# A change to a kernel

A Trainium2 kernel in raw Bass. Each change is traced through the code before it is run; then its result is given, and at the end why.

## The inputs

From the reference program:

~~~python
kernel_name = 'mk_cond_resid_d2_seqx_r8_0d1b16'
~~~

The reference program's inputs, by name, type and shape:

~~~text
x: float32 [8, 128, 512]
itok_Bx16_0_63: int32 [8, 16]
itok_B_207_1644: int32 [8]
itok_B_0_7: int32 [8]
L0_cond_Wq: float32 [4096, 512]
L0_cond_Wk: float32 [1024, 512]
L0_cond_Wv: float32 [1024, 512]
L0_cond_Wo: float32 [512, 4096]
L0_cond_q_norm_w: float32 [128]
L0_cond_k_norm_w: float32 [128]
L0_cond_k_cache: float32 [64, 32, 8, 128]
L0_cond_v_cache: float32 [64, 32, 8, 128]
L1_cond_W: float32 [512, 512]
L1_cond_Wr: float32 [8, 512]
L1_cond_A: float32 [8, 16, 512]
L1_cond_B: float32 [8, 512, 16]
~~~

## The kernel

This version passes the check below. Parts that the changes do not touch are left out, as marked.

~~~python
from contextlib import ExitStack
import numpy as np
import concourse.bass as bass
from concourse import mybir
F32 = mybir.dt.float32
F32R = mybir.dt.float32r
BF16 = mybir.dt.bfloat16
I32 = mybir.dt.int32
U32 = mybir.dt.uint32
ALU = mybir.AluOpType
ACT = mybir.ActivationFunctionType
AX_X = mybir.AxisListType.X
P = 128
B = 8
S = 128
HID = 512
D = 128
HALF = D // 2
HK = 8
REP = 4
PAGES, PSIZE, NPP = 64, 32, 16
L = PSIZE * NPP
KEYS = L + S
KT = KEYS // P
CT = L // P
KH = KEYS // 2
KC = HID // P
QW = REP * D
WW = QW + 2 * D
NH = REP + 1
# ... lines 31 to 35 left out
HB = B // 2
SCALE = 1.0 / float(np.sqrt(D))
NORM_EPS = 1e-6
# ... lines 39 to 43 left out
C_IDENT = C_INVF + HALF
# ... lines 45 to 49 left out
I_LEN = I_BLOCK + B * CT
I_LANG = I_LEN + B
I_END = I_LANG + B
TWO_PI = 2.0 * np.pi
TWO_PI_A = round(TWO_PI * 2**12) / 2**12
TWO_PI_B = float(np.float32(TWO_PI - TWO_PI_A))
PI_BELOW = 3.1415925
UNITS = ["Q", "O", "T0", "T1", "Y", "T2", "QT", "KTC", "KV", "KTN", "T3", "TN"]
NU = len(UNITS)
NBANK = 4
SPLITS = KC + 2
# ... lines 61 to 72 stand in the diff
WARM = 20
TURN_X = {(B - 1, "QT"): 3, (B - 1, "KTC"): 4, (B - 1, "KTN"): 5}
SECOND = {(G - 2, "Q"): (0, 0), (G - 2, "KV"): (0, 1), (G - 1, "Q"): (1, 0), (G - 1, "KV"): (1, 1)}
def attention_lora(nc, xT, x, wqkv, wo, kv, normw, kpos, consts, ints, w1, wB, out):
    with ExitStack() as ctx:
        def sb(name, shape, dt=F32):
            return ctx.enter_context(nc.sbuf_tensor(name, shape, dt))
        def sem(name):
            return ctx.enter_context(nc.semaphore(name))
        xt_hi, xt_lo = sb("xt_hi", [P, 2, KC * S], F32R), sb("xt_lo", [P, 2, KC * S], F32R)
        w_raw = sb("w_raw", [P, RING, WP])
        w_hi, w_lo = sb("w_hi", [P, 2, KC * WW], F32R), sb("w_lo", [P, 2, KC * WW], F32R)
        wo_raw = sb("wo_raw", [P, RING, OP])
        wo_hi, wo_lo = sb("wo_hi", [P, 2, REP * HID], F32R), sb("wo_lo", [P, 2, REP * HID], F32R)
        xsplit = nc.dram_tensor("xsplit", (B, P, 2, KC * S), F32).ap()
        kv_raw = sb("kv_raw", [P, 2, CT, 2 * D])
        y = sb("y", [P, B, HID])
        mask = sb("mask", [P, B, KEYS], BF16)
        cos = sb("cos", [P, B, HALF])
        sin = sb("sin", [P, B, D])
        cst = sb("cst", [P, C_END])
        cin = sb("cin", [P, I_END], I32)
        nw = sb("nw", [P, NH, D])
        raw = sb("raw", [P, 2, WW])
        wr = sb("wr", [P, NH, D])
        u = sb("u", [P, NH, D])
        rot = sb("rot", [P, NH, D])
        m2 = sb("m2", [P, NH, D])
# ... lines 101 to 109 left out
        sumsq = sb("sumsq", [P, NH])
        meansq = sb("meansq", [P, NH])
        rstd = sb("rstd", [P, NH])
        mhalf = sb("mhalf", [P, NH])
# ... lines 114 to 132 left out
        def head_weights(h):
            return (w_hi[:, h % 2, :].rearrange("p (k n) -> p k n", k=KC),
                    w_lo[:, h % 2, :].rearrange("p (k n) -> p k n", k=KC))
        def split_cols(g):
            if 2 <= g < HB:
                return w_hi[:, 1, (g + 2) * KC * S:(g + 3) * KC * S], w_lo[:, 1, (g + 2) * KC * S:(g + 3) * KC * S]
            return xt_hi[:, g % 2, :], xt_lo[:, g % 2, :]
        def xt_tile(part, g, k):
            return split_cols(g)[part][:, k * S:(k + 1) * S]
        def final_x(b):
            if b < 2:
                return wo_hi[:, 0, (b + 1) * HID:(b + 2) * HID], wo_lo[:, 0, (b + 1) * HID:(b + 2) * HID]
            if b < 6:
                return w_hi[:, 1, b * KC * S:(b + 1) * KC * S], w_lo[:, 1, b * KC * S:(b + 1) * KC * S]
            return xt_hi[:, b % 2, :], xt_lo[:, b % 2, :]
        def w_piece(n):
            return slice(n % B * (WP if n < (HK - 1) * B else WP1), (n % B + 1) * (WP if n < (HK - 1) * B else WP1))
        def wo_piece(n):
            return slice(n % B * OP, (n % B + 1) * OP)
        def first_w(k):
            return (wr, u, rot, m2)[k][:].rearrange("p h d -> p (h d)")[:, 0:QW]
        first_kv = w_raw[:].rearrange("p r n -> p (r n)")[:, 0:KC * 2 * D].rearrange("p (k n) -> p k n", k=KC)
        first_wo = y[:, HB:B, :].rearrange("p b h -> p (b h)")
# ... lines 156 to 162 stand in the diff
        s_wraw = [sem(f"w_piece{n}_landed") for n in range(RING)]
        s_woraw = [sem(f"wo_piece{n}_landed") for n in range(RING)]
        s_xkept = [sem("split_x_even_kept"), sem("split_x_odd_kept")]
        s_xback = [sem("split_x_even_back"), sem("split_x_odd_back")]
        s_kv = [sem("kv0_landed"), sem("kv1_landed")]
        pe_q, pe_kv, pe_qt, pe_ktc, pe_ktn = sem("pe_q"), sem("pe_kv"), sem("pe_qt"), sem("pe_ktc"), sem("pe_ktn")
        pe_s, pe_t, pe_tn, pe_o, pe_y = sem("pe_s"), sem("pe_t"), sem("pe_tn"), sem("pe_o"), sem("pe_y")
        pe_xt, pe_ar, pe_half, pe_ht, pe_out = sem("pe_xt"), sem("pe_ar"), sem("pe_half"), sem("pe_ht"), sem("pe_out")
        a_xhi, a_whi, a_wohi = sem("a_xhi"), sem("a_whi"), sem("a_wohi")
        a_sincos, a_exp, a_q, a_kv, a_sq = sem("a_sincos"), sem("a_exp"), sem("a_q"), sem("a_kv"), sem("a_sq")
        a_qt, a_ktc, a_ktn, a_pt, a_norm, a_o = sem("a_qt"), sem("a_ktc"), sem("a_ktn"), sem("a_pt"), sem("a_norm"), sem("a_o")
        a_vhi, a_table, a_h, a_ge, a_ht = sem("a_vhi"), sem("a_table"), sem("a_h"), sem("a_ge"), sem("a_ht")
        d_tab, d_xlo, d_wlo, d_wolo, d_rows = sem("d_tab"), sem("d_xlo"), sem("d_wlo"), sem("d_wolo"), sem("d_rows")
        d_mask, d_bias, d_ang, d_ss, d_u, d_m2 = sem("d_mask"), sem("d_bias"), sem("d_ang"), sem("d_ss"), sem("d_u"), sem("d_m2")
        d_qt, d_ktc, d_ktn, d_max, d_pt = sem("d_qt"), sem("d_ktc"), sem("d_ktn"), sem("d_max"), sem("d_pt")
        d_recip, d_olo, d_y = sem("d_recip"), sem("d_olo"), sem("d_y")
# ... lines 179 to 184 stand in the diff
        def wait(eng, s, g, per=1, nth=None):
            count = g * per + (per if nth is None else nth)
            if g >= 0:
                eng.wait_ge(s, count)
# ... lines 189 to 199 left out
        def turned(s, unit):
            return TURN_X.get((s - (G - B), unit))
        def wait_bank(pe, s, unit):
            n = UNITS.index(unit)
            while True:
# ... lines 205 to 210 left out
                if turned(s, UNITS[n]) is not None:
                    pe.wait_ge(d_xlo, B + turned(s, UNITS[n]) + 1)
# ... lines 213 to 236 left out
        def base_half(b, half):
            return (halves_bank(b, 1)[:, 0:HID - WLH], slice(WLH, HID)) if half else (halves_bank(b, 0)[:, 0:WLH], slice(0, WLH))
        def expert_bank(b):
            return halves_bank(b, 1)[:, HID - WLH:WLH]
        def result_bank(b):
# ... lines 242 to 259 stand in the diff
                for part in range(2):
                    sp.dma_start(xsplit[c, :, part, :], split_cols(c)[part].bitcast(F32)).then_inc(s_xkept[c % 2], 16)
            def fetch_x(g):
                sp.wait_ge(pe_kv, g - 1)
                if g < B + 2:
                    sp.wait_ge(s_xkept[g % 2], 32 * (B // 2))
                sp.dma_start(xt_hi[:, g % 2, :].bitcast(F32), xsplit[g % B, :, 0, :]).then_inc(s_xback[g % 2], 16)
                sp.dma_start(xt_lo[:, g % 2, :].bitcast(F32), xsplit[g % B, :, 1, :]).then_inc(s_xback[g % 2], 16)
            def natural_x(half):
                sp.wait_ge(d_xlo, (half + 1) * HB)
                for j in range(HB):
                    sp.dma_start(y[:, half * HB + j, :], x[half * HB + j]).then_inc(s_y[j], 16)
            def w_load(n):
                sp.wait_ge(d_wlo, SPLITS + max(0, n - RING + 1))
                src = wqkv[n // B + 1] if n < (HK - 1) * B else w1
                c = w_piece(n)
                sp.dma_start(w_raw[:, n % RING, 0:c.stop - c.start], src[:, c]).then_inc(s_wraw[n % RING], 16)
            def wo_load(n):
                if n == 0:
                    sp.wait_ge(d_mask, B)
                if n >= RING:
                    sp.wait_ge(d_wolo, REP + n - RING + 1)
                src = wo[n // B + 1] if n < (HK - 1) * B else wB
                sp.dma_start(wo_raw[:, n % RING, :], src[:, wo_piece(n)]).then_inc(s_woraw[n % RING], 16)
            def first_queries(k):
                sp.dma_start(first_w(k), w0[:, k, 0:QW]).then_inc(s_w0[k], 16)
# ... lines 286 to 299 stand in the diff
            keep_x(1)
            for s in range(G):
                if s == 0:
# ... lines 303 to 314 stand in the diff
                    natural_x(1)
                if s + 1 in WO_MID:
                    wo_load(WO_MID[s + 1])
                for n in WO_AT.get(s + 1, ()):
# ... lines 319 to 321 left out
            for b in range(B):
                sp.wait_ge(d_fin, b + 1)
                sp.dma_start(out[b], y[:, b, :]).then_inc(s_out, 16)
            sp.wait_ge(s_out, 16 * B)
        @block.gpsimd
        def _(pool):
            nc.gpsimd.memset(mhalf[:], -0.5).then_inc(p_init, 1)
            nc.gpsimd.memset(top[:], 0.0).then_inc(p_init, 1)
            def gather(g):
# ... lines 331 to 341 stand in the diff
            def inverse_norms(g):
                wait(pool, d_ss, g)
                if g == 1:
# ... lines 345 to 351 stand in the diff
                wait(pool, pe_ktn, g - 1)
                nc.gpsimd.tensor_tensor(rot[:].rearrange("p h (t d) -> p (h t) d", t=2),
                                        u[:].rearrange("p h (t d) -> p (h t) d", t=2),
                                        cos[:, g % B, :].unsqueeze(1).to_broadcast([P, 2 * NH, HALF]),
                                        ALU.mult).then_inc(p_m1, 1)
            def step(s):
                g1 = s + 1
                if has(g1):
                    inverse_norms(g1)
                    wait(pool, p_rstd, g1)
                    wait(pool, d_u, g1 - 1)
                    nc.gpsimd.tensor_tensor(wr[:], nw[:], rstd[:].unsqueeze(2).to_broadcast([P, NH, D]),
                                            ALU.mult).then_inc(p_wr, 1)
                    times_cosine(g1)
                    wait(pool, p_m1, g1 - 1)
                    wait(pool, d_m2, g1)
                    for a, c in ((0, HALF), (HALF, 0)):
                        nc.gpsimd.tensor_tensor(rot[:, :, a:a + HALF], rot[:, :, a:a + HALF],
                                                m2[:, :, c:c + HALF], ALU.add).then_inc(p_rot, 1)
                if has(s):
                    cached, new = kv_raw[:, s % 2, :, D:2 * D], raw[:, s % 2, QW + D:WW]
                    wait(pool, a_vhi, s, 2)
                    nc.gpsimd.tensor_tensor(v_lo[:, 0:CT, :], cached, v_hi[:, 0:CT, :].bitcast(F32), ALU.subtract).then_inc(p_v, 1)
                    nc.gpsimd.tensor_tensor(v_lo[:, CT, :], new, v_hi[:, CT, :].bitcast(F32), ALU.subtract).then_inc(p_v, 1)
                    if has(s + 2):
                        gather(s + 2)
                        gather_dma(s + 2)
# ... lines 379 to 402 stand in the diff
                    wait(act, pe_q, B * (h - 1) - 1)
                elif n % B == 1:
                    wait(act, pe_kv, B * (h - 1) - 1)
                elif n == B - 3:
# ... lines 407 to 411 left out
                nc.scalar.activation(w_hi[:, h % 2, c], w_raw[:, n % RING, 0:c.stop - c.start], ACT.Copy).then_inc(a_whi, 1)
            def wo_split(n):
# ... lines 414 to 417 left out
                nc.scalar.activation(wo_hi[:, h % 2, wo_piece(n)], wo_raw[:, n % RING, :], ACT.Copy).then_inc(a_wohi, 1)
            def first_wo_split(h):
                if h == 0:
                    act.wait_ge(s_wo0, 16)
                c = slice(h * HID, (h + 1) * HID)
                nc.scalar.activation(wo_hi[:, 0, c], first_wo[:, c], ACT.Copy).then_inc(a_wohi, 1)
            def expert_products(b):
# ... lines 425 to 430 left out
                elif b < B - 2:
                    act.wait_ge(d_base, 2 * b + 1)
                nc.scalar.activation(hflat[:, b * ER:(b + 1) * ER], expert_bank(b)[:, 0:ER], ACT.Copy).then_inc(a_h, 1)
            def sines():
                act.wait_ge(d_ang, 1)
                ang = ps[:, 0, 0:B * HALF].rearrange("p (b d) -> p b d", b=B)
                nc.scalar.activation(sin[:, :, 0:HALF], ang, ACT.Sin).then_inc(a_sincos, 1)
            def cosines():
                absang = ps[:, 1, 0:B * HALF].rearrange("p (b d) -> p b d", b=B)
                nc.scalar.activation(cos[:], absang, ACT.Sin, bias=halfpi[:, 0:1], scale=-1.0).then_inc(a_sincos, 1)
            def turn_x(s, unit):
                c = turned(s, unit)
                if c is not None:
                    act.wait_ge(pe_xt, c + 1)
                    nc.scalar.activation(final_x(c)[0], bank(unit), ACT.Copy).then_inc(a_xhi, 1)
            def final_turn(c):
# ... lines 447 to 451 left out
                nc.scalar.activation(final_x(c)[0], final_turn_bank(c), ACT.Copy).then_inc(a_xhi, 1)
            def queries(g):
                wait(act, pe_q, g)
                wait(act, d_u, g - 2)
                nc.scalar.activation(raw[:, g % 2, 0:QW], query_bank(g), ACT.Copy).then_inc(a_q, 1)
            def keys_values(g):
                wait(act, pe_kv, g)
                wait(act, p_v, g - 2, 2)
                nc.scalar.activation(raw[:, g % 2, QW:WW], keys_values_bank(g)[:, 0:2 * D], ACT.Copy).then_inc(a_kv, 1)
            def squares(g):
                wait(act, a_kv, g)
                wait(act, a_q, g)
                wait(act, d_m2, g - 1)
# ... lines 465 to 467 left out
                elif g == 1:
                    act.wait_ge(d_cos, 1)
                nc.scalar.activation((wr if g == 0 else u)[:].rearrange("p h d -> p (h d)"), raw[:, g % 2, 0:QW + D],
                                     ACT.Square).then_inc(a_sq, 1)
            def turned_queries(g):
                wait(act, pe_qt, g)
                nc.scalar.activation(qt_hi[:], bank("QT"), ACT.Copy).then_inc(a_qt, 1)
            def cached_keys(g):
                wait(act, pe_ktc, g)
                nc.scalar.activation(kt_hi[:, 0:L], bank("KTC"), ACT.Copy).then_inc(a_ktc, 1)
            def new_keys(g):
                wait(act, pe_ktn, g)
                nc.scalar.activation(kt_hi[:, L:KEYS], bank("KTN")[:, 0:S], ACT.Copy).then_inc(a_ktn, 1)
            def step(s):
                g1, g2 = s + 1, s + 2
# ... lines 483 to 486 left out
                def norm(h):
                    wait(act, d_recip, s, 4, h + 1)
                    nc.scalar.activation(ps[:, h, :], ps[:, h, :], ACT.Copy, scale=recip[:, s % 2, h:h + 1]).then_inc(a_norm, 1)
                def probs(h):
                    wait(act, pe_t, s, 4, h + 1)
                    nc.scalar.activation(pt_hi[:, 0:CT, h, :], bank(f"T{h}").rearrange("p (t q) -> p t q", t=CT),
                                         ACT.Copy).then_inc(a_pt, 1)
                if has(g1):
                    if s > 0:
# ... lines 496 to 503 stand in the diff
                    exps(1)
                    norm(1)
                if s == G:
                    expert_products(2)
                if has(g2):
                    queries(g2)
                if has(s) and s >= G - HB + 1:
                    final_turn(s - (G - HB + 1))
                if has(s):
                    if HB <= s + 3 < B:
                        split_x(s + 3)
                    exps(2)
                    norm(2)
                if has(s - 1):
                    wait(act, pe_o, s - 1)
                    wait(act, pe_y, s - 2)
                    nc.scalar.activation(o_hi[:], bank("O"), ACT.Copy).then_inc(a_o, 1)
                if has(s):
                    probs(0)
                    wait_kv(act, s)
                    wait(act, a_kv, s)
# ... lines 525 to 530 stand in the diff
                        w_split(W_MID[s])
                    if s in WO_MID:
# ... lines 533 to 542 stand in the diff
                for n in W_AT.get(s, ()):
                    w_split(n)
                if has(g1):
                    new_keys(g1)
                for n in WO_AT.get(s, ()):
                    wo_split(n)
                for unit in ("QT", "KTC", "KV", "KTN"):
                    turn_x(s, unit)
                if has(s):
# ... lines 552 to 557 stand in the diff
            nc.scalar.activation(unused[:], mhalf[:, 0:1], ACT.Sin).then_inc(a_table, 1)
            wh = head_weights(0)[0]
            def first_kv_high(c):
                act.wait_ge(s_w0kv[c], 16)
                k = slice(c * KC // 2, (c + 1) * KC // 2)
# ... lines 563 to 591 stand in the diff
                act.wait_ge(d_gd, c + 1)
                nc.scalar.activation(ge[:, c * HB:(c + 1) * HB], gd[:, c * HB:(c + 1) * HB], ACT.Exp).then_inc(a_ge, 1)
            def gated(c):
                act.wait_ge(pe_ht, c + 1)
                nc.scalar.activation(pt_hi[:, c, :, :].rearrange("p h q -> p (h q)"), ps_w[:, c, :], ACT.Copy).then_inc(a_ht, 1)
# ... lines 597 to 608 left out
        def _(dve):
            def low(out_ap, full, hi):
                return nc.vector.tensor_tensor(out_ap, full, hi.bitcast(F32), ALU.subtract)
            def w_split(n):
                dve.wait_ge(a_whi, SPLITS + n + 1)
                h, c = n // B + 1, w_piece(n)
                low(w_lo[:, h % 2, c], w_raw[:, n % RING, 0:c.stop - c.start], w_hi[:, h % 2, c]).then_inc(d_wlo, 1)
            def wo_split(n):
                dve.wait_ge(a_wohi, REP + n + 1)
                h, c = n // B + 1, wo_piece(n)
                low(wo_lo[:, h % 2, c], wo_raw[:, n % RING, :], wo_hi[:, h % 2, c]).then_inc(d_wolo, 1)
            def first_wo_split(h):
                dve.wait_ge(a_wohi, h + 1)
                c = slice(h * HID, (h + 1) * HID)
# ... lines 623 to 629 stand in the diff
                                            ALU.mult).then_inc(d_mask, 1)
            def biases():
                for b in range(B):
                    nc.vector.tensor_scalar(lang_bias[:, b, :], cst[:, C_EXPERT:C_ROW], langf[:, b:b + 1], LANG_BIAS,
                                            ALU.is_equal, ALU.mult).then_inc(d_bias, 1)
            def biased(b):
                dve.wait_ge(pe_ar, b + 1)
                nc.vector.tensor_tensor(logits[:, b, :], expert_bank(b)[:, ER:ER + E], lang_bias[:, b, :],
                                        ALU.add).then_inc(d_lg, 1)
            def add_half(b, half):
                if half == 0 and b < 2:
                    dve.wait_ge(pe_half, b + 1)
                product, cols = base_half(b, half)
                nc.vector.tensor_tensor(y[:, b, cols], product, y[:, b, cols], ALU.add).then_inc(d_base, 1)
# ... lines 644 to 646 left out
            def final_turn(c):
                dve.wait_ge(a_xhi, B + c + 1)
                low(final_x(c)[1], final_turn_bank(c), final_x(c)[0]).then_inc(d_xlo, 1)
            def turn_x(s, unit):
                c = turned(s, unit)
                if c is not None:
                    dve.wait_ge(a_xhi, B + c + 1)
                    low(final_x(c)[1], bank(unit), final_x(c)[0]).then_inc(d_xlo, 1)
            def sums_of_squares(g):
                wait(dve, a_sq, g)
                wait(dve, p_rstd, g - 1)
                nc.vector.tensor_reduce(sumsq[:], (wr if g == 0 else u)[:], AX_X, ALU.add).then_inc(d_ss, 1)
# ... lines 659 to 664 stand in the diff
                                        ALU.mult).then_inc(d_m2, 1)
            def turned_queries(g):
                wait(dve, a_qt, g)
                low(qt_lo[:], bank("QT"), qt_hi[:]).then_inc(d_qt, 1)
            def cached_keys(g):
                wait(dve, a_ktc, g)
                low(kt_lo[:, 0:L], bank("KTC"), kt_hi[:, 0:L]).then_inc(d_ktc, 1)
            def new_keys(g):
                wait(dve, a_ktn, g)
                low(kt_lo[:, L:KEYS], bank("KTN")[:, 0:S], kt_hi[:, L:KEYS]).then_inc(d_ktn, 1)
            def step(s):
                g1, b = s + 1, s % B
                def halves(keys):
                    return keys.rearrange("p (c k) -> p c k", c=2)
                def rowmax(h):
# ... lines 680 to 683 left out
                    nc.vector.tensor_tensor_reduce(out=halves(ps[:, h, :]), in0=ps_s[:, h % 2, :, 0:KH], in1=halves(mask[:, b, :]),
                                                   scale=-SCALE, scalar=3.0e38, op0=ALU.add, op1=ALU.min,
                                                   accum_out=negmax[:, s % 2, h:h + 1]).then_inc(d_max, 1)
                def over_sum(h):
                    wait(dve, a_exp, s, 4, h + 1)
                    wait(dve, a_norm, s - 2, 4)
                    nc.vector.reciprocal(recip[:, s % 2, h:h + 1], rowsum[:, s % 2, h:h + 1]).then_inc(d_recip, 1)
                def probs(h):
# ... lines 692 to 703 stand in the diff
                    add_half(s - (G - 2), 0)
# ... lines 705 to 712 stand in the diff
                    wo_split(n)
# ... lines 714 to 720 stand in the diff
                    wait(dve, p_wr, g1 - 1)
# ... lines 722 to 728 stand in the diff
                if has(s - 1):
                    wait(dve, a_o, s - 1)
                    low(o_lo[:], bank("O"), o_hi[:]).then_inc(d_olo, 1)
# ... lines 732 to 742 left out
                if has(s):
                    rowmax(3)
                    probs(0)
# ... lines 746 to 751 stand in the diff
                    wait(dve, pe_y, s - 1)
                    yb = y[:, (s - 1) % B, :]
                    nc.vector.tensor_tensor(yb, bank("Y"), yb, ALU.add).then_inc(d_y, 1)
# ... lines 755 to 779 stand in the diff
                    biased(s - (G - 2))
                    add_half(s - (G - 2), 1)
                for unit in ("QT", "KTC", "KTN"):
                    turn_x(s, unit)
                if has(s):
                    probs(3)
                    wait(dve, a_pt, s, 5)
                    low(pt_lo[:, CT, :, :].rearrange("p h q -> p (h q)"), bank("TN"),
                        pt_hi[:, CT, :, :].rearrange("p h q -> p (h q)")).then_inc(d_pt, 1)
# ... lines 789 to 791 left out
            def tab(ins):
                ins.then_inc(d_gate, 1)
                n_tab[0] += 1
                dve.wait_ge(d_gate, n_tab[0])
            ang = ps[:, 0, 0:B * HALF].rearrange("p (b d) -> p b d", b=B)
            absang = ps[:, 1, 0:B * HALF].rearrange("p (b d) -> p b d", b=B)
            turns = ps[:, 2, 0:B * HALF].rearrange("p (b d) -> p b d", b=B)
            whole = ps[:, 3, 0:B * HALF].bitcast(I32).rearrange("p (b d) -> p b d", b=B)
            wh, wl = head_weights(0)
            def first_w_low(k):
                dve.wait_ge(a_whi, 2 + k + 1)
                low(wl[:, k, 0:QW], first_w(k), wh[:, k, 0:QW]).then_inc(d_wlo, 1)
            def first_kv_low(c):
                dve.wait_ge(a_whi, c + 1)
                k = slice(c * KC // 2, (c + 1) * KC // 2)
                low(wl[:, k, QW:WW], first_kv[:, k, :], wh[:, k, QW:WW]).then_inc(d_wlo, 1)
# ... lines 808 to 811 left out
            def gates(c):
                half = slice(c * HB, (c + 1) * HB)
                batches = range(c * HB, (c + 1) * HB)
                def first_index(n, values):
# ... lines 816 to 820 left out
                    tab(nc.vector.tensor_tensor(gate[:, n, half, :], cst[:, C_EXPERT:C_ROW].unsqueeze(1).to_broadcast([P, HB, E]),
                                                topf[:, n, half].unsqueeze(2).to_broadcast([P, HB, E]), ALU.is_equal))
                dve.wait_ge(d_gate, n_tab[0])
                nc.vector.tensor_tensor(gd[:, half].unsqueeze(2), top[:, half, 1:2], top[:, half, 0:1], ALU.subtract).then_inc(d_gd, 1)
                first_index(0, logits)
                tab(nc.vector.scalar_tensor_tensor(out=others[:, half, :], in0=gate[:, 0, half, :], scalar=MASKED, in1=logits[:, half, :],
                                                   op0=ALU.mult, op1=ALU.add))
                first_index(1, others)
                dve.wait_ge(a_ge, c + 1)
                tab(nc.vector.tensor_scalar(gs[:, half], ge[:, half], 1.0, None, ALU.add))
                tab(nc.vector.reciprocal(gd[:, half], gs[:, half]))
                tab(nc.vector.tensor_scalar(gw[:, 0, half], gd[:, half], LORA_SCALING, None, ALU.mult))
                tab(nc.vector.tensor_tensor(gw[:, 1, half], gw[:, 0, half], ge[:, half], ALU.mult))
                for n in range(2):
                    tab(nc.vector.tensor_tensor(gate[:, n, half, :], gate[:, n, half, :],
                                                gw[:, n, half].unsqueeze(2).to_broadcast([P, HB, E]), ALU.mult))
                tab(nc.vector.tensor_tensor(gate[:, 0, half, :], gate[:, 0, half, :], gate[:, 1, half, :], ALU.add))
                dve.wait_ge(a_h, (c + 1) * HB)
                hh = hflat[:, c * HB * ER:(c + 1) * HB * ER].rearrange("p (e r) -> p e r", r=R)
                nc.vector.tensor_tensor(hh, hh, gate[:, 0, half, :].rearrange("p b e -> p (b e)").unsqueeze(2).to_broadcast([P, HB * E, R]),
                                        ALU.mult).then_inc(d_hg, 1)
            def less_turns(part):
                tab(nc.vector.scalar_tensor_tensor(out=ang, in0=turns, scalar=-part, in1=ang, op0=ALU.mult, op1=ALU.add))
            tab(nc.vector.memset(halfpi[:], float(np.pi / 2)))
            dve.wait_ge(s_ints, 16)
            tab(nc.vector.tensor_copy(blkf[:].rearrange("p b t -> p (b t)"), cin[:, I_BLOCK:I_LEN]))
            tab(nc.vector.tensor_copy(lenf[:], cin[:, I_LEN:I_LANG]))
            tab(nc.vector.tensor_copy(langf[:], cin[:, I_LANG:I_END]))
            dve.wait_ge(s_cst, 16)
            tab(nc.vector.tensor_scalar(blkf[:], blkf[:], float(PSIZE), cst[:, C_SLOT:C_SLOT + 1], ALU.mult, ALU.add))
            nc.vector.tensor_scalar(rows[:], blkf[:], -float(PAGES * PSIZE), None, ALU.add).then_inc(d_rows, 1)
# ... lines 852 to 898 stand in the diff
                dve.wait_ge(a_ht, c + 1)
                low(pt_lo[:, c, :, :].rearrange("p h q -> p (h q)"), ps_w[:, c, :],
                    pt_hi[:, c, :, :].rearrange("p h q -> p (h q)")).then_inc(d_ht, 1)
            def add_experts(b):
                dve.wait_ge(pe_out, b + 1)
                nc.vector.tensor_tensor(y[:, b, :], result_bank(b), y[:, b, :], ALU.add).then_inc(d_fin, 1)
# ... lines 905 to 919 left out
        def _(pe):
            def turn_x(s, unit):
# ... lines 922 to 926 left out
                for k in range(KC):
                    last = nc.tensor.transpose(bank(unit)[:, k * S:(k + 1) * S], y[:, c, k * P:(k + 1) * P], ident)
# ... lines 929 to 941 left out
            def half_layer(s, unit):
# ... lines 943 to 946 left out
                pe.wait_ge(d_xlo, B + b + 1)
# ... lines 948 to 950 left out
            def free_second_layer(b):
                pe.wait_ge(d_xlo, B + b + 1)
# ... lines 953 to 968 left out
            def project_queries(g):
                if g < B:
                    pe.wait_ge(d_xlo, g + 1)
# ... lines 972 to 981 left out
                three_passes(query_bank(g), [(xt_tile(0, g, k), xt_tile(1, g, k), wh[:, k, 0:QW], wl[:, k, 0:QW])
                                         for k in range(KC)], before=weights_split).then_inc(pe_q, 1)
            def turn_new_keys(g):
# ... lines 985 to 988 left out
                nc.tensor.transpose(bank("KTN")[:, 0:S], rot[:, REP, :], ident).then_inc(pe_ktn, 1)
            def project_keys_values(g, new_keys_of=None):
# ... lines 991 to 1000 left out
                three_passes(keys_values_bank(g)[:, 0:2 * D], [(xt_tile(0, g, k), xt_tile(1, g, k), wh[:, k, QW:WW], wl[:, k, QW:WW])
                                                      for k in range(KC)], before=between).then_inc(pe_kv, 1)
            def turn_queries(g):
                if g == 0:
                    pe.wait_ge(a_scaled, 2)
                    pe.wait_ge(d_scaled, NH - 2)
# ... lines 1007 to 1019 left out
            def step(s):
                g1, g2 = s + 1, s + 2
# ... lines 1022 to 1066 left out
                if has(s) and s >= G - HB + 1:
                    pe.wait_ge(d_xlo, B + s - (G - HB + 1) + 1)
# ... lines 1069 to 1073 left out
                if has(s - 1):
# ... lines 1075 to 1077 left out
                    def output_weights_split(h):
                        if s == 1:
                            pe.wait_ge(d_wolo, h + 1)
                        elif (s - 1) % B == 0 and h == 0:
                            pe.wait_ge(d_wolo, REP + s - 1)
                    three_passes(bank("Y"), [(o_hi[:, h * S:(h + 1) * S], o_lo[:, h * S:(h + 1) * S],
                                              wo_hi[:, side, h * HID:(h + 1) * HID], wo_lo[:, side, h * HID:(h + 1) * HID])
                                             for h in range(REP)], before=output_weights_split).then_inc(pe_y, 1)
# ... lines 1086 to 1107 left out
            pe.wait_ge(d_xlo, 1)
# ... lines 1109 to 1123 left out
            def lora(b):
# ... lines 1125 to 1127 left out
                if b == 0:
                    pe.wait_ge(d_wolo, REP + (HK - 1) * B + 2)
# ... lines 1130 to 1150 left out
def kernel(**inputs):
# ... lines 1152 to 1158 left out
    xT = x.transpose(2, 0, 1).reshape(KC, P, 2, B * S // 2).transpose(2, 1, 0, 3).reshape(2, P, -1)
# ... lines 1160 to 1190 left out
~~~

## The check

Each version is built for the chip and then run in the instruction-level simulator with its race detector on. The run must end, and the outputs must be finite and agree with the reference within bounds. A version can fail by a data race, a semaphore race, a deadlock, NaN or inf, wrong values, a read of memory that it has not written, or a refusal by the build. The simulator fills memory that was never written with NaN and refuses most reads of bytes that still belong to an earlier tile. The race detector takes semaphore waits and drains, with what follows from them, as order. Queue order serves between TensorE's matmuls and transposes, except in the row-tile case below; on another engine it does not order a compute instruction's write after an earlier compute instruction's read, whatever the distance. It also counts as data races, when nothing orders them, two engines on one PSUM bank and 32-partition quadrant, reads included; two matmuls from different row tiles of one tiling mode into one bank and quadrant; and two Pool instructions in which different Q7 cores both read or both write the same 16 partitions, the cores being counted from each operand's start partition. A wait on an engine's compute instruction covers its earlier compute instructions. Most reads of SBUF or PSUM bytes last written under another tensor's name are refused, padding included.

## Change 1, to the kernel above

~~~diff
--- before.py
+++ after.py
@@ -61,12 +61,13 @@
 WP = KC * WW // B
 WP1 = KC * WL // B
 OP = REP * HID // B
+MASK_AT = {0: [1], 1: [2], 2: [3, 4], 3: [5, 6], 4: [7]}
 W_AT = {2: [2], 3: [4], 4: [6]}
 W_MID = {1: 0, 2: 1, 3: 3, 4: 5, 5: 7}
 for n in range(B, HK * B):
     W_AT[n - 3] = [n]
-WO_AT = {3: [0], 4: [1], 5: [2], 6: [4], 7: [6], 8: [7]}
-WO_MID = {6: 3, 7: 5}
+WO_AT = {5: [0], 6: [2], 7: [4], 8: [6, 7]}
+WO_MID = {6: 1, 7: 3, 8: 5}
 for n in range(B, (HK - 1) * B + 2):
     WO_AT[n + 1] = [n]
 RING = 3
@@ -156,7 +157,7 @@
         ps_s = ctx.enter_context(nc.psum_tensor("ps_s", [P, 2, 2, 512], F32))
         ps_w = ctx.enter_context(nc.psum_tensor("ps_w", [P, NBANK, 512], F32))
         s_ints, s_cst, s_nw, s_kpos = sem("ints_landed"), sem("consts_landed"), sem("norms_landed"), sem("key_numbers_landed")
-        s_xt = [sem(f"x_transposed{n}_landed") for n in range(3)]
+        s_xt = [sem(f"x_transposed{n}_of_a_half_landed") for n in range(HB)]
         s_y, s_out = [sem(f"x{n}_of_a_half_landed") for n in range(HB)], sem("out_stored")
         s_w0 = [sem(f"first_wqkv{k}_landed") for k in range(KC)]
         s_w0kv, s_wo0 = [sem("first_kv_weights0_landed"), sem("first_kv_weights1_landed")], sem("first_wo_landed")
@@ -179,6 +180,7 @@
         d_base, d_gate, d_lg, d_gd, d_hg, d_ht, d_fin = sem("d_base"), sem("d_gate"), sem("d_lg"), sem("d_gd"), sem("d_hg"), sem("d_ht"), sem("d_fin")
         p_init, p_ms, p_rstd, p_wr, p_m1, p_rot = sem("p_init"), sem("p_ms"), sem("p_rstd"), sem("p_wr"), sem("p_m1"), sem("p_rot")
         d_cos, d_rot, d_scaled, a_scaled = sem("d_cos"), sem("d_rot"), sem("d_scaled"), sem("a_scaled")
+        d_ms = sem("d_ms")
         p_v, p_rows = sem("p_v"), sem("p_rows")
         def has(g):
             return 0 <= g < G
@@ -242,18 +244,20 @@
             return (ps_w[:, 2, :], ps_w[:, 3, :], ps_w[:, 0, :], ps_s[:, 0, 1, :],
                     ps_w[:, 2, :], ps_w[:, 3, :], ps_s[:, 0, 0, :], ps_s[:, 1, 0, :])[b]
         kpos_stage = wo_raw[:].rearrange("p r n -> p (r n)")[:, 0:KEYS]
-        def xt_stage(half, c0, c1):
-            return y[:, half * HB:(half + 1) * HB, :].rearrange("p b h -> p (b h)").rearrange(
-                "p (k n) -> p k n", k=KC)[:, :, c0 * S:c1 * S]
+        def xt_stage(c):
+            return by_chunk(y[:, c, :])
         def by_chunk(cols):
             return cols.rearrange("p (k s) -> p k s", k=KC)
         hflat = w_raw[:].rearrange("p r n -> p (r n)")[:, 0:B * ER]
         block = ctx.enter_context(nc.Block())
         @block.sync
         def _(sp):
-            def x_transposed(n, half, c0, c1):
-                sp.dma_start(xt_stage(half, c0, c1), xT[half].rearrange("p (k n) -> p k n", k=KC)[:, :, c0 * S:c1 * S]
-                             ).then_inc(s_xt[n], 16)
+            def x_transposed(c):
+                if c >= HB:
+                    sp.wait_ge(d_wolo, c - HB + 1)
+                cols = slice(c % HB * S, (c % HB + 1) * S)
+                sp.dma_start(xt_stage(c), xT[c // HB].rearrange("p (k n) -> p k n", k=KC)[:, :, cols]
+                             ).then_inc(s_xt[c % HB], 16)
             def keep_x(c):
                 sp.wait_ge(a_xhi, c + 1)
                 sp.wait_ge(d_xlo, c + 1)
@@ -286,14 +290,15 @@
             w0 = wqkv[0].rearrange("p (k n) -> p k n", k=KC)
             sp.dma_start(cin[:], ints[:, :]).then_inc(s_ints, 16)
             sp.dma_start(cst[:], consts[:, :]).then_inc(s_cst, 16)
-            x_transposed(0, 0, 0, 2)
+            x_transposed(0)
             for c in range(2):
                 k = slice(c * KC // 2, (c + 1) * KC // 2)
                 sp.dma_start(first_kv[:, k, :], w0[:, k, QW:WW]).then_inc(s_w0kv[c], 16)
             for k in range(KC):
                 first_queries(k)
             sp.dma_start(nw[:].rearrange("p h d -> p (h d)"), normw[:, :]).then_inc(s_nw, 16)
-            x_transposed(1, 0, 2, 4)
+            for c in range(1, HB):
+                x_transposed(c)
             sp.dma_start(kpos_stage, kpos[:, :]).then_inc(s_kpos, 16)
             sp.dma_start(first_wo, wo[0]).then_inc(s_wo0, 16)
             keep_x(0)
@@ -303,12 +308,15 @@
                     keep_x(2)
                     keep_x(3)
                     natural_x(0)
-                    sp.wait_ge(d_wolo, REP)
-                    x_transposed(2, 1, 0, 4)
                 if s + 1 in W_MID:
                     w_load(W_MID[s + 1])
                 for n in W_AT.get(s + 1, ()):
                     w_load(n)
+                if s == 0:
+                    x_transposed(HB)
+                elif s == 1:
+                    for c in range(HB + 1, B):
+                        x_transposed(c)
                 if HB <= s + 3 < B:
                     keep_x(s + 3)
                 if s == HB:
@@ -331,11 +339,11 @@
                 pool.wait_ge(d_rows, 1)
                 nc.gpsimd.tensor_scalar(rows[:, g % B, :], rows[:, g % B, :], float(PAGES * PSIZE), None,
                                         ALU.add).then_inc(p_rows, 1)
-            def gather_dma(g):
+            def gather_dma(g, t0=0, t1=CT):
                 wait(pool, p_rows, g)
                 wait(pool, pe_ktc, g - 2)
                 wait(pool, p_v, g - 2, 2)
-                for t in range(CT):
+                for t in range(t0, t1):
                     pool.indirect_dma_start(kv_raw[:, g % 2, t, :], None, kv[:, :],
                                             bass.IndirectOffsetOnAxis(rows[:, g % B, t:t + 1], 0)
                                             ).then_inc(s_kv[g % 2], 16)
@@ -345,7 +353,7 @@
                     pool.wait_ge(a_scaled, 2)
                     pool.wait_ge(d_scaled, NH - 2)
                 nc.gpsimd.tensor_scalar(meansq[:], sumsq[:], 1.0 / D, NORM_EPS, ALU.mult, ALU.add).then_inc(p_ms, 1)
-                wait(pool, p_ms, g)
+                wait(pool, p_ms, g - 1)
                 nc.gpsimd.tensor_tensor(rstd[:], meansq[:], mhalf[:], ALU.pow).then_inc(p_rstd, 1)
             def times_cosine(g):
                 wait(pool, d_u, g)
@@ -379,24 +387,25 @@
             pool.wait_ge(d_rows, 1)
             for g in range(2):
                 gather(g)
-            pool.wait_ge(s_w0[1], 16)
+            pool.wait_ge(s_w0[0], 16)
             gather_dma(0)
+            pool.wait_ge(s_xt[1], 16)
+            gather_dma(1, 0, 2)
             pool.wait_ge(p_init, 2)
-            inverse_norms(0)
-            gather_dma(1)
+            pool.wait_ge(d_ms, 1)
+            nc.gpsimd.tensor_tensor(rstd[:], meansq[:], mhalf[:], ALU.pow).then_inc(p_rstd, 1)
+            gather_dma(1, 2, CT)
             pool.wait_ge(s_nw, 16)
             for s in range(G + 1):
                 step(s)
         @block.scalar
         def _(act):
             def split_x(c):
-                half = c // HB
-                if c == 0 or c == 2 or c == HB:
-                    act.wait_ge(s_xt[c // 2], 16)
+                act.wait_ge(s_xt[c % HB], 16 * (c // HB + 1))
                 if c >= HB:
                     wait(act, pe_kv, c - 2)
                     act.wait_ge(s_xkept[c % 2], 32 * (c // 2))
-                nc.scalar.activation(by_chunk(split_cols(c)[0]), xt_stage(half, c % HB, c % HB + 1), ACT.Copy).then_inc(a_xhi, 1)
+                nc.scalar.activation(by_chunk(split_cols(c)[0]), xt_stage(c), ACT.Copy).then_inc(a_xhi, 1)
             def w_split(n):
                 h = n // B + 1
                 if n % B == 0:
@@ -496,8 +505,9 @@
                         keys_values(g1)
                     squares(g1)
                 if s == 0:
-                    for h in range(REP // 2):
-                        first_wo_split(h)
+                    split_x(3)
+                elif s == 1:
+                    first_wo_split(2)
                 if has(s):
                     exps(0)
                     norm(0)
@@ -525,6 +535,8 @@
                     wait(act, pe_o, s - 1)
                     nc.scalar.activation(v_hi[:, 0:CT, :], kv_raw[:, s % 2, :, D:2 * D], ACT.Copy).then_inc(a_vhi, 1)
                     nc.scalar.activation(v_hi[:, CT, :], raw[:, s % 2, QW + D:WW], ACT.Copy).then_inc(a_vhi, 1)
+                if s == 1:
+                    first_wo_split(3)
                 if has(s):
                     probs(1)
                     if s in W_MID:
@@ -533,10 +545,10 @@
                         wo_split(WO_MID[s])
                     exps(3)
                     norm(3)
+                if s == 0:
+                    first_wo_split(0)
+                if has(s):
                     probs(2)
-                if s == 0:
-                    for h in range(REP // 2, REP):
-                        first_wo_split(h)
                 if has(g1):
                     turned_queries(g1)
                     cached_keys(g1)
@@ -552,6 +564,8 @@
                     probs(3)
                     wait(act, pe_tn, s)
                     nc.scalar.activation(pt_hi[:, CT, :, :].rearrange("p h q -> p (h q)"), bank("TN"), ACT.Copy).then_inc(a_pt, 1)
+                if s == 0:
+                    first_wo_split(1)
                 if G - 2 <= s < G:
                     expert_products(s - (G - 2))
             act.wait_ge(p_init, 2)
@@ -563,29 +577,28 @@
                 nc.scalar.activation(wh[:, k, QW:WW], first_kv[:, k, :], ACT.Copy).then_inc(a_whi, 1)
             split_x(0)
             first_kv_high(0)
-            split_x(1)
             first_kv_high(1)
             for k in range(KC):
                 act.wait_ge(s_w0[k], 16)
                 nc.scalar.activation(wh[:, k, 0:QW], first_w(k), ACT.Copy).then_inc(a_whi, 1)
             keys_values(0)
-            split_x(2)
-            split_x(3)
             sines()
             queries(0)
             squares(0)
+            split_x(1)
             cosines()
             act.wait_ge(a_table, 1)
             nc.scalar.activation(unused[:], mhalf[:, 0:1], ACT.Exp).then_inc(a_table, 1)
+            cached_keys(0)
             queries(1)
-            cached_keys(0)
             act.wait_ge(d_rot, 2)
-            act.wait_ge(p_rstd, 1)
+            wait(act, p_rstd, 0)
             for h in range(2):
                 nc.scalar.activation(rot[:, h, :], rot[:, h, :], ACT.Copy, scale=rstd[:, h:h + 1]).then_inc(a_scaled, 1)
-            keys_values(1)
+            split_x(2)
             turned_queries(0)
             new_keys(0)
+            keys_values(1)
             for s in range(G + 1):
                 step(s)
             def second_expert(c):
@@ -623,7 +636,7 @@
                 low(wo_lo[:, 0, c], first_wo[:, c], wo_hi[:, 0, c]).then_inc(d_wolo, 1)
             def split_x(c):
                 dve.wait_ge(a_xhi, c + 1)
-                low(by_chunk(split_cols(c)[1]), xt_stage(c // HB, c % HB, c % HB + 1), by_chunk(split_cols(c)[0])).then_inc(d_xlo, 1)
+                low(by_chunk(split_cols(c)[1]), xt_stage(c), by_chunk(split_cols(c)[0])).then_inc(d_xlo, 1)
             def masks(b0, b1):
                 for b in range(b0, b1):
                     nc.vector.tensor_scalar(mask[:, b, :], kpos_stage, lenf[:, b:b + 1], MASKED, ALU.is_ge,
@@ -659,6 +672,7 @@
             def times_sine(g):
                 wait(dve, d_u, g)
                 if g == 1:
+                    dve.wait_ge(d_tab, 1)
                     dve.wait_ge(d_rot, 2)
                 wait(dve, p_rot, g - 2, 2)
                 nc.vector.tensor_tensor(m2[:], u[:], sin[:, g % B, :].unsqueeze(1).to_broadcast([P, NH, D]),
@@ -692,12 +706,18 @@
                     wait(dve, a_pt, s, 5, h + 1)
                     low(pt_lo[:, 0:CT, h, :], bank(f"T{h}").rearrange("p (t q) -> p t q", t=CT),
                         pt_hi[:, 0:CT, h, :]).then_inc(d_pt, 1)
+                if s == 0:
+                    sums_of_squares(1)
                 if has(s):
                     rowmax(0)
                     rowmax(1)
                     over_sum(0)
-                if has(g1):
+                if s == 0:
+                    nc.vector.tensor_scalar(sin[:, :, HALF:D], sin[:, :, 0:HALF], -1.0, None, ALU.mult).then_inc(d_tab, 1)
+                elif has(g1):
                     sums_of_squares(g1)
+                if s == 1:
+                    first_wo_split(1)
                 if has(s):
                     over_sum(1)
                 if G - 2 <= s < G:
@@ -705,8 +725,8 @@
                 if s == G:
                     biased(2)
                     add_base(2)
-                if s in (1, 2):
-                    masks(3 * s - 1, 3 * s + 1)
+                if s == 1:
+                    first_wo_split(2)
                 for n in W_AT.get(s - 1, ()):
                     w_split(n)
                 for n in WO_AT.get(s - 1, ()):
@@ -714,7 +734,7 @@
                 if has(s):
                     rowmax(2)
                 if s == 0:
-                    split_x(3)
+                    over_sum(2)
                 if has(s) and s >= G - HB + 1:
                     final_turn(s - (G - HB + 1))
                 if has(g1):
@@ -722,7 +742,9 @@
                     wait(dve, d_ss, g1)
                     nc.vector.tensor_tensor(u[:].rearrange("p h d -> p (h d)"), raw[:, g1 % 2, 0:QW + D],
                                             wr[:].rearrange("p h d -> p (h d)"), ALU.mult).then_inc(d_u, 1)
-                if has(s):
+                if s == 1:
+                    first_wo_split(3)
+                if has(s) and s > 0:
                     over_sum(2)
                 if has(g1):
                     times_sine(g1)
@@ -746,6 +768,8 @@
                 if has(s):
                     probs(1)
                     over_sum(3)
+                for c in MASK_AT.get(s, ()):
+                    masks(c, c + 1)
                 if 0 < s <= B:
                     dve.wait_ge(s_y[(s - 1) % HB], 16 * ((s - 1) // HB + 1))
                 if has(s - 1):
@@ -755,25 +779,20 @@
                 if HB <= s + 3 < B:
                     split_x(s + 3)
                 if s == 0:
-                    first_wo_split(0)
-                    first_wo_split(1)
+                    split_x(3)
                 if has(s):
                     probs(2)
-                if s == 0:
-                    first_wo_split(2)
                 if has(g1):
                     turned_queries(g1)
                     cached_keys(g1)
                 if s == 0:
-                    first_wo_split(3)
+                    first_wo_split(0)
                 if s in W_MID:
                     w_split(W_MID[s])
                 if s in WO_MID:
                     wo_split(WO_MID[s])
                 if has(g1):
                     new_keys(g1)
-                if s in (1, 2):
-                    masks(3 * s + 1, 3 * s + 2)
                 if s == G - 2:
                     dve.wait_ge(d_bias, B)
                 if G - 2 <= s < G:
@@ -852,47 +871,49 @@
             tab(nc.vector.tensor_scalar(pos[:], lenf[:], cst[:, C_ROW:C_ROW + 1], None, ALU.add))
             tab(nc.vector.tensor_tensor(ang, cst[:, C_INVF:C_INVF + HALF].unsqueeze(1).to_broadcast([P, B, HALF]),
                                         pos[:].unsqueeze(2).to_broadcast([P, B, HALF]), ALU.mult))
+            tab(nc.vector.tensor_scalar(whole, ang, float(1.0 / TWO_PI), None, ALU.mult))
+            tab(nc.vector.tensor_copy(turns, whole))
             split_x(0)
-            tab(nc.vector.tensor_scalar(whole, ang, float(1.0 / TWO_PI), None, ALU.mult))
+            less_turns(TWO_PI_A)
             first_kv_low(0)
-            tab(nc.vector.tensor_copy(turns, whole))
+            less_turns(TWO_PI_B)
             first_kv_low(1)
-            less_turns(TWO_PI_A)
             first_w_low(0)
-            less_turns(TWO_PI_B)
-            for k in range(1, KC):
-                first_w_low(k)
             tab(nc.vector.tensor_scalar(ang, ang, PI_BELOW, -PI_BELOW, ALU.min, ALU.max))
+            first_w_low(1)
             nc.vector.scalar_tensor_tensor(out=absang, in0=ang, scalar=-1.0, in1=ang, op0=ALU.mult, op1=ALU.max).then_inc(d_ang, 1)
-            split_x(1)
-            dve.wait_ge(a_sincos, 1)
-            nc.vector.tensor_scalar(sin[:, :, HALF:D], sin[:, :, 0:HALF], -1.0, None, ALU.mult).then_inc(d_tab, 1)
+            first_w_low(2)
+            first_w_low(3)
             wait(dve, a_kv, 0)
             wait(dve, a_q, 0)
             dve.wait_ge(s_nw, 16)
             nc.vector.tensor_tensor(u[:].rearrange("p h d -> p (h d)"), raw[:, 0, 0:QW + D], nw[:].rearrange("p h d -> p (h d)"),
                                     ALU.mult).then_inc(d_u, 1)
             sums_of_squares(0)
-            dve.wait_ge(d_tab, 1)
-            times_sine(0)
+            dve.wait_ge(a_sincos, 1)
+            wait(dve, d_u, 0)
+            nc.vector.tensor_tensor(m2[:].rearrange("p h (t d) -> p (h t) d", t=2), u[:].rearrange("p h (t d) -> p (h t) d", t=2),
+                                    sin[:, 0, 0:HALF].unsqueeze(1).to_broadcast([P, 2 * NH, HALF]), ALU.mult).then_inc(d_m2, 1)
+            wait(dve, d_ss, 0)
+            nc.vector.tensor_scalar(meansq[:], sumsq[:], 1.0 / D, NORM_EPS, ALU.mult, ALU.add).then_inc(d_ms, 1)
+            split_x(1)
             dve.wait_ge(a_sincos, 2)
             nc.vector.tensor_tensor(rot[:].rearrange("p h (t d) -> p (h t) d", t=2), u[:].rearrange("p h (t d) -> p (h t) d", t=2),
                                     cos[:, 0, :].unsqueeze(1).to_broadcast([P, 2 * NH, HALF]), ALU.mult).then_inc(d_cos, 1)
             dve.wait_ge(d_m2, 1)
             dve.wait_ge(d_cos, 1)
-            for a, c in ((0, HALF), (HALF, 0)):
-                nc.vector.tensor_tensor(rot[:, :, a:a + HALF], rot[:, :, a:a + HALF], m2[:, :, c:c + HALF],
-                                        ALU.add).then_inc(d_rot, 1)
+            for a, c, op in ((0, HALF, ALU.subtract), (HALF, 0, ALU.add)):
+                nc.vector.tensor_tensor(rot[:, :, a:a + HALF], rot[:, :, a:a + HALF], m2[:, :, c:c + HALF], op).then_inc(d_rot, 1)
             dve.wait_ge(d_rot, 2)
             wait(dve, p_rstd, 0)
-            for h in range(2, NH):
+            for h in range(NH - 1, 1, -1):
                 nc.vector.tensor_scalar(rot[:, h, :], rot[:, h, :], rstd[:, h:h + 1], None, ALU.mult).then_inc(d_scaled, 1)
             cached_keys(0)
-            split_x(2)
             turned_queries(0)
             new_keys(0)
+            split_x(2)
             dve.wait_ge(s_kpos, 16)
-            masks(0, 2)
+            masks(0, 1)
             for s in range(G + 1):
                 step(s)
             def gated(c):
~~~

### Trace

1. Hunks in order.
- Tables: `MASK_AT` is new; `WO_AT` and `WO_MID` move wo pieces 0 to 7 to steps 5 to 8.
- `s_xt` becomes HB semaphores; `d_ms` is new.
- `xt_stage(c)` becomes `y[:, c, :]`; `x_transposed(c)` is per batch, with a `d_wolo` wait for c >= HB.
- SP: batch 0, then 1 to 3, in the prologue; 4 at s = 0; 5 to 7 at s = 1.
- Pool: `gather_dma` takes t0 and t1; the `p_ms` wait drops by one; the prologue power reads DVE's `meansq`.
- ACT: `split_x` waits per batch; `first_wo_split` 0 and 1 at s = 0, 2 and 3 at s = 1; prologue reordered.
- DVE: first rotation uses half the sine table with subtract; negated sines move to step 0; `first_wo_split` 0 at s = 0 and 1, 2, 3 at s = 1; masks follow `MASK_AT`; `over_sum(2)` moves.

2. Staging in `y`. Does `x_transposed(4)` overwrite first wo weights still in use? `first_wo` is `y[:, HB:B, :]`, and head h occupies `y[:, 4+h, :]`. The DMA waits `d_wolo >= c - HB + 1`, so c = 4 needs 1 and c = 7 needs 4. DVE increments `d_wolo` only after `dve.wait_ge(a_wohi, h + 1)`, so both readers of that slab are finished. The column slice `c % HB * S` and the k-by-s view match the destination's 512 columns.

3. `s_xt[c % HB]`: can two increments meet one wait? `s_xt[0]` receives 16 from batch 0 and 16 from batch 4. The second DMA follows `d_wolo >= 1`, which follows ACT's `first_wo_split(0)`, which follows ACT's wait in `split_x(0)`. Pool also waits on `s_xt[1]` at 16; the second increment there follows `d_wolo >= 2`, from DVE step 1, and DVE has already waited for `p_rstd >= 1`, which Pool issues after that wait. Ordered.

4. First norms. `meansq` is written by DVE with `d_ms`, and Pool waits `d_ms >= 1` before the power. For g = 1, `wait(pool, p_ms, g - 1)` is `p_ms >= 1`, the first increment now that the prologue no longer makes one. Pool's rewrite of `meansq` follows `d_ss >= 2`, whose producer waits `p_rstd >= 1`, so the earlier read is covered. The rewrite of `sumsq` is covered by the same wait.

5. First rotation. Formerly m2 = u·[sin, -sin], both halves added. Now m2 = u·[sin, sin]; the low half subtracts m2's high half and the high half adds the low one. The values are the same. `times_sine(1)` waits `d_tab >= 1` for the negated half. The staged weights in `u`, `rot` and `m2` were read before `pe_q`, whose `a_q` DVE awaits; the line where PE waits for those splits is left out.

6. Step 0 queues. ACT's `split_x(3)` stands after `squares(1)`; DVE's counterpart stands after `probs(1)` and `over_sum(3)`, so DVE waits on something ACT issues earlier. `over_sum(2)` at s = 0 stands right after `rowmax(2)` and needs `exps(2)` on ACT; that comes after `queries(2)`, which waits `d_u >= 1` from the prologue. No printed cycle here. `first_wo_split(0)` on ACT follows `norm(3)`, whose `over_sum(3)` precedes DVE's `first_wo_split(0)`. That closes too.

7. Step 1: do the two engines' placements of `first_wo_split` agree? Head 1: ACT issues it at the end of step 0, raising `a_wohi` to 2; DVE takes it after `sums_of_squares(2)`. Head 2: ACT issues it before `exps(0)`, raising `a_wohi` to 3; DVE takes it after `over_sum(1)`. Both are in time.

8. Head 3. DVE's order in step 1, from the printed lines: `rowmax(0)`, `rowmax(1)`, `over_sum(0)`, sums, head 1, `over_sum(1)`, head 2, `rowmax(2)`, the multiply into `u`, then
`if s == 1: first_wo_split(3)`, and only afterwards `if has(s) and s > 0: over_sum(2)`.
The split begins with `dve.wait_ge(a_wohi, h + 1)`, that is `a_wohi >= 4`.
ACT's order in step 1: head 2 (`a_wohi` = 3), `exps(0)`, `norm(0)`, `exps(1)`, `norm(1)`, `queries(3)`, `split_x(4)`, `exps(2)`, `norm(2)`, the copy of O, `probs(0)`, the two `v_hi` copies, then `first_wo_split(3)`, which would make `a_wohi` = 4.
Here `norm(2)` begins with `wait(act, d_recip, s, 4, h + 1)`: 1·4 + 3 = 7.

9. Can `d_recip` reach 7 otherwise? Its printed producer is `over_sum`, one increment each. Step 0 gives 4; step 1's `over_sum(0)` and `over_sum(1)` give 5 and 6. The seventh is `over_sum(2)`, behind DVE's wait on `a_wohi >= 4`. Can `a_wohi` reach 4 otherwise? Its other producer is ACT's `wo_split`; the earliest printed entry is `WO_AT[5] = [0]`, `WO_MID` starts at 6, and the loop for n >= 8 starts at `WO_AT[9]`. Before `norm(2)` only heads 0, 1 and 2 have counted, so it stays at 3. ACT waits at 6 for 7, and DVE at 3 for 4.

10. Could either queue step past its wait? The Trainium skill's PSUM page says the ScalarE and VectorE queues are strict FIFO, and the waits stand in each engine's own stream. Nothing later in either stream can run first. At s = 0 this trap was avoided because `over_sum(2)` moved up; at s = 1 it stays behind the split.

11. Remaining places, briefly. `MASK_AT` covers batches 1 to 7 by step 4, each mask ahead of its own step, and batch 0 stays in the prologue. SP at s = 1 waits for `d_wolo >= 4` for batch 7, so it stops behind the same cycle. Splitting `gather_dma(1)` as 0 to 2 and 2 to CT leaves four increments on `s_kv[1]`.

12. Weighing: the staging, the semaphore reuse and the new rotation close on printed waits. The crossed waits of step 8 depend on no timing and are met in step 1, before any output. The forecast is that ACT and DVE wait for each other for ever.

Verdict before the run: it deadlocks (chance of passing: 3 in 100).

### Result

The version deadlocked.

~~~text
DeadlockException: Deadlock detected!
simulate(): machine quiescent with 15 timeline(s) still parked — deadlock:
  Core 0: DVE waits for ACT, ACT waits for DVE.
  Core 0: DVE is stuck at I-6506 (TensorTensor, kernel.py:624): a_wohi (Sem149) is 3 and must be >= 4. ACT I-2853 (Activation, kernel.py:432) would add 1, but comes 6 instructions after I-2843, where ACT is stuck; 58 more instructions would add to it.
  Core 
~~~

## Trying a fix

Step 8 of the trace found this: the message's DVE wait, `a_wohi` at 3 where 4 is needed, is `first_wo_split(3)` at s = 1. The ACT increment it names comes after `norm(2)`, whose `d_recip` count needs `over_sum(2)` behind DVE's wait.

~~~diff
--- before.py
+++ after.py
@@ -509,4 +509,5 @@
                 elif s == 1:
                     first_wo_split(2)
+                    first_wo_split(3)
                 if has(s):
                     exps(0)
@@ -536,6 +537,4 @@
                     nc.scalar.activation(v_hi[:, 0:CT, :], kv_raw[:, s % 2, :, D:2 * D], ACT.Copy).then_inc(a_vhi, 1)
                     nc.scalar.activation(v_hi[:, CT, :], raw[:, s % 2, QW + D:WW], ACT.Copy).then_inc(a_vhi, 1)
-                if s == 1:
-                    first_wo_split(3)
                 if has(s):
                     probs(1)
~~~

ACT now raises `a_wohi` to 4 before `exps(0)` of step 1, so DVE passes its split and reaches `over_sum(2)`. For h = 3 the moved copy has no wait of its own; its input landed before head 0, and its place in `wo_hi` has no printed earlier user. Heads 2 and 3 stay in step 1 with unchanged counts. What remains is a fault that the deadlock hid, in the moved wo pieces, masks or later staging. Chance of passing: 86 in 100.

The patched version passed the check.

The pass confirms that ACT's copy for head 3 can stand before `exps(0)` in step 1; the patched version was not run on a chip. The patch cures the crossed waits and adds no wait. It gives up the change's later place for that copy on ACT, which now stands ahead of four exponentials. Moving DVE's head 3 behind `over_sum(2)` would also break the printed cycle, but would rest on left-out PE lines. No run tested the other hunks alone.

## Why change 1 failed

The deciding rule follows from the code: each engine runs its own stream in order, so an increment that stands behind a blocked wait cannot come. The Trainium skill's PSUM page supports this for ScalarE and VectorE. Before the change, DVE's head 3 came after `over_sum(3)` and ACT's after `norm(3)`, both in step 0, so neither half stood inside the other engine's exchange of sums. A chip would hang too (not run).

The trace in hindsight. The forecast was right. Steps 8 and 9 decided it, and their counts hold. Step 10 is false where it says "At s = 0 this trap was avoided because `over_sum(2)` moved up": at s = 0 no wo split stands in that place on DVE, since `first_wo_split(0)` stands after `over_sum(3)`, and ACT's after `norm(3)`, as step 6 itself says. That slip does not touch the verdict. The result settles that `a_wohi` stops at 3; that ACT stops at `norm(2)` is likely and agrees with the code. Step 5 leaned on a left-out PE line; that the patched version passes supports its rotation and staging in the simulator. Step 12 is too strong where it says that the new rotation closes on printed waits, since a wait that step 5 needs is on that left-out line. The patched version showed no second fault.

To carry over. When paired work on two in-order engines is moved, list each engine's new order in that step and check that neither waits for something the other issues only after a wait on it; here DVE's half of one split stood before `over_sum(2)` while ACT's half stood after `norm(2)`.
